# A change to a kernel

A Trainium2 kernel in raw Bass. Each change is traced through the code before it is run; then its result is given, and at the end why.

## The inputs

From the reference program:

~~~python
kernel_name = 'mk_adaln_attn_ffn_d1_seqx_r4_f3e687'
~~~

The reference program's inputs, by name, type and shape:

~~~text
x: float32 [4, 512, 512]
fside_BxSxS_0: float32 [4, 512, 512]
cond_512: float32 [4, 128]
L0_cond_w: float32 [512]
L0_cond_u: float32 [512]
L0_attn_Wq: float32 [512, 2048]
L0_attn_Wk: float32 [512, 2048]
L0_attn_Wv: float32 [512, 2048]
L0_attn_Wo: float32 [2048, 512]
L0_attn_betas: float32 [1, 16, 1, 128]
L0_cond2_w: float32 [512]
L0_cond2_u: float32 [512]
L0_ffn_W1: float32 [2048, 512]
L0_ffn_W2: float32 [512, 2048]
L0_ffn_W3: float32 [2048, 512]
~~~

## The kernel

This version passes the check below. Parts that the changes do not touch are left out, as marked.

~~~python
from contextlib import ExitStack
import concourse.bass as bass
from concourse import mybir
F32 = mybir.dt.float32
F32R = mybir.dt.float32r
ALU = mybir.AluOpType
ACT = mybir.ActivationFunctionType
AX_X = mybir.AxisListType.X
P = 128
NB = 4
T = 512
C = 512
NC = C // P
H = 16
SEG = 128
NSEG = T // SEG
NG = 8
NN = NB * NG
HID = 2048
SCALE = float(P) ** -0.5
RSQ = float(HID) ** -0.5
NEG = -3.0e38
NEAR_ONE = 1.0 - 2.0 ** -24
NRING = 6
VW = 144
NSTAGE = 4
class Passed:
    def __init__(self, e):
        self.e = e
        self.past = {}
    def wait_ge(self, sem, value):
        if value > self.past.get(sem.name, 0):
            self.past[sem.name] = value
            self.e.wait_ge(sem, value)
def seg(s):
    return slice(SEG * s, SEG * s + SEG)
TILES = [(i, b, c) for i, b, cs in ((0, 0, (0, 1, 2, 3)), (0, 1, (0, 1, 2, 3)), (1, 0, (0, 1, 2, 3)),
                                    (0, 2, (0, 1, 2, 3)), (1, 1, (0, 1)), (0, 3, (0, 1, 2, 3)), (1, 1, (2, 3)),
                                    (1, 2, (0, 1, 2, 3)), (1, 3, (0, 1, 2, 3))) for c in cs]
NT = len(TILES)
NA = 24
FIRSTS = [t for t, x in enumerate(TILES) if x[0] == 0]
SCAN = (("df", 1200), ("nf", 1200), ("er", 0), ("di", 80), ("ni", 80), ("db", 1200), ("mn", 420), ("nb", 1200),
        ("ek", 0), ("d2", 740), ("n2", 740), ("mu", 490), ("ekv", 0), ("d3", 690), ("eu", 0), ("rc0", 900),
        ("rc1", 900), ("euv", 0), ("rc2", 900), ("rc3", 900), ("oy", 740), ("yh", 0))
HADAMARD = (("load", 0), ("lv0", 1380), ("lv1", 1380), ("lv2", 1380), ("lv3", 1380), ("mult", 300), ("hi", 300),
            ("lo", 1250))
MODULATE = (("zload", 600), ("zsig", 600), ("t0", 690), ("t1", 690), ("t2", 690), ("t3", 690),
            ("z0", 0), ("z1", 0), ("z2", 0), ("z3", 0))
STEPS = [(name, t, cost) for t in range(4, NA) for name, cost in SCAN]
STEPS += [("hstart", 0, 3000)] + [(name, i - 1 if name == "mult" else i, cost) for i in range(8)
                                  for name, cost in HADAMARD if (name, i) != ("mult", 0)] + [("mult", 7, 300)]
STEPS += [(name, b, cost) for b in range(2) for name, cost in MODULATE]
NSLOT = 8
ROOM = (700, 1000, 1000, 1400, 900, 700, 900, 1000)
BURST_ROOM = (700, 900, 2200, 4500, 3600, 4800, 2900, 4400)
def is_burst(n):
    return n % 4 == 0 and n > 0
def shared_out():
    upto, at, left = {}, 0, 0
    for n in range(NN):
        for k in range(NSLOT):
            left = min(left, 0) + (BURST_ROOM if is_burst(n) else ROOM)[k]
            gate = k in (1, 2, 3)
            while at < len(STEPS) and left > 0:
                name, i, cost = STEPS[at]
                if name == "mult" and not gate:
                    break
                if name == "z0" and i == 1 and n < NN - 1:
                    break
                if name == "df" and TILES[i][:2] == (0, 2) and n < 7:
                    break
                if name == "df" and TILES[i][:2] == (0, 3) and n < 15:
                    break
                at += 1
                left -= cost
                if name == "mult":
                    break
            upto[n, k] = at
    return upto, at
UPTO, DONE = shared_out()
LATE = (("zload", 0), ("zsig", 0), ("zt", 690), ("zh", 0), ("zl", 690))
FSTEPS = [(name, t, cost) for t in range(NA, NT) for name, cost in SCAN + LATE]
FROOM = (1400, 1400, 1900, 1900)
LAST_ROOM = (3500, 3500, 3500, 3500)
def shared_out_ffn():
    upto, at, left = {}, 0, 0
    for u in range(17):
        for k in range(4):
            left = min(left, 0) + (FROOM if u else LAST_ROOM)[k]
            while at < len(FSTEPS) and left > 0:
                left -= FSTEPS[at][2]
                at += 1
            upto[u, k] = at
    assert at == len(FSTEPS)
    return upto
FUPTO = shared_out_ffn()
def weight_stream():
    stream = [("v", 0), ("k", 0), ("q", 0)]
    for n in range(NN):
        if n + 1 < NN:
            stream.append(("v", n + 1))
        if is_burst(n):
            stream += [("o", 8 * (n // 4 - 1) + i) for i in range(8)]
        if n + 1 < NN:
            stream += [("k", n + 1), ("q", n + 1)]
    stream += [("1", 0), ("3", 0)] + [("o", 8 * 7 + i) for i in range(8)] + [("2", 0)]
    for g in range(1, 2 * NG):
        stream += [("1", g), ("3", g), ("2", g)]
    return stream
STREAM = weight_stream()
PLACE = {x: i for i, x in enumerate(STREAM)}
NW = len(STREAM)
def places():
    slot, before, at = [], [], 0
    last = {}
    for i in range(NW):
        while STREAM[i][0] in "o2" and last.get(at % NRING) in (PLACE["1", 0], PLACE["3", 0]):
            at += 1
        slot.append(at % NRING)
        before.append(last.get(at % NRING, -1))
        last[at % NRING] = i
        at += 1
    return slot, before
SLOT, BEFORE = places()
def kept(i):
    kind, m = STREAM[i]
    return kind in "vkqo" and m < 8
def again(i):
    kind, m = STREAM[i]
    return kind in "vkqo" and m >= 8
def by_scalar(i):
    return STREAM[i][0] in "ovk132" or i < 3
SPLIT = [i for i in range(NW) if not again(i)]
NS = len(SPLIT)
SPLIT_NO = {i: k for k, i in enumerate(SPLIT)}
HI_A = [sum(2 for j in SPLIT if j < i and by_scalar(j)) for i in range(NW + 1)]
HI_P = [sum(2 for j in SPLIT if j < i and not by_scalar(j)) for i in range(NW + 1)]
def saves(slot, i):
    return sum(1 for j in range(i) if SLOT[j] == slot and kept(j))
def fetches(slot, i):
    return sum(1 for j in range(i) if SLOT[j] == slot and again(j))
def adaln_attn_ffn(nc, xT_d, fT_d, cond_d, wu_d, wq_d, wk_d, wv_d, wo_d, betas_d,
                   w1_d, w3_d, w2_d, ident_d, mask_d, had_d, out_d):
    beta_s = nc.dram_tensor("beta_s", [2, H, P], F32).ap()
    ratio_s = nc.dram_tensor("ratio_s", [NB, NC, P, T], F32).ap()
    x1_s = nc.dram_tensor("x1_s", [NB, P, NC, T], F32).ap()
    w2_s = nc.dram_tensor("w2_s", [8, P, 16, 64], F32).ap()
    high_s = {k: nc.dram_tensor(f"high_{k}", [8, P, 1024], F32).ap() for k in "vkqo"}
    low_s = {k: nc.dram_tensor(f"low_{k}", [8, P, 1024], F32).ap() for k in "vkqo"}
    weights_d = {"q": wq_d, "k": wk_d, "v": wv_d, "o": wo_d, "1": w1_d, "3": w3_d}
    with ExitStack() as ctx:
        def sb(stack, name, shape, dt=F32):
            return stack.enter_context(nc.sbuf_tensor(name, shape, dt))
        def sems(names):
            return [ctx.enter_context(nc.semaphore(n)) for n in names.split()]
        G = [ctx.enter_context(nc.psum_tensor(f"psG{i}", [P, 512], F32)) for i in range(2)]
        X = [ctx.enter_context(nc.psum_tensor(f"psX{i}", [P, 512], F32)) for i in range(2)]
        Y = [ctx.enter_context(nc.psum_tensor(f"psY{i}", [P, 512], F32)) for i in range(2)]
        Z = [ctx.enter_context(nc.psum_tensor(f"psZ{i}", [P, 512], F32)) for i in range(2)]
        yh = [sb(ctx, f"yh{i}", [P, NC, T], F32R) for i in range(2)]
        yl = [sb(ctx, f"yl{i}", [P, NC, T], F32R) for i in range(2)]
        wh = [sb(ctx, f"wh{i}", [P, 1024], F32R) for i in range(NRING)]
        wl = [sb(ctx, f"wl{i}", [P, 1024], F32R) for i in range(NRING)]
        stage = [sb(ctx, f"stage{i}", [P, 512]) for i in range(NSTAGE)]
        wu = sb(ctx, "wu", [P, 4, NC])
        ucut = sb(ctx, "ucut", [P, 2, NC])
        dec0 = sb(ctx, "dec0", [P, 2, NC])
        dec = sb(ctx, "dec", [P, NB, 2, NC])
        gain = sb(ctx, "gain", [P, NB, 2, NC])
        ends = sb(ctx, "ends", [P, 2, NB, 2, NC])
        last = sb(ctx, "last", [P, 2])
        tf = sb(ctx, "tf", [P, 4, NB])
        sb(ctx, "pad0", [P, 8])
        two = ExitStack()
        kx = [sb(two, f"kx{i}", [P, T]) for i in range(2)]
        EK, EKV, EU, EUV, NF, DF, ER, OY = (
            sb(two, n, [P, T]) for n in ("EK", "EKV", "EU", "EUV", "NF", "DF", "ER", "OY"))
        NBK = sb(two, "NBK", [P, T])
        DBK = sb(two, "DBK", [P, T])
        two.close()
        three = ExitStack()
        HA = [sb(three, f"HA{i}", [P, 1024]) for i in range(2)]
        HB, HO = (sb(three, n, [P, 1024]) for n in ("HB", "HO"))
        HH = sb(three, "HH", [P, 1024], F32R)
        HL = sb(three, "HL", [P, 1024], F32R)
        hadf = sb(three, "hadf", [P, P])
        had = sb(three, "had", [P, P], F32R)
        three.close()
        sg = [sb(ctx, f"sg{i}", [P, T]) for i in range(6)]
        rt = [sb(ctx, f"rt{i}", [P, T]) for i in range(2)]
        hh = [sb(ctx, "hh0", [P, 2, T], F32R)]
        hl = [sb(ctx, "hl0", [P, 2, T], F32R)]
        sb(ctx, "pad", [P, 512])
        one = ExitStack()
        xb = sb(one, "xb", [P, NC, T])
        ah = sb(one, "ah", [P, 16, 256], F32R)
        al = sb(one, "al", [P, 16, 256], F32R)
        qT = sb(one, "qT", [P, 2, T])
        kT = sb(one, "kT", [P, 2, T])
        sq = sb(one, "sq", [P, 2, T])
        sk = sb(one, "sk", [P, 2, T])
        v = [sb(one, f"v{i}", [P, NSEG, 2, VW]) for i in range(2)]
        vs = sb(one, "vs", [P, NSEG, 2, P])
        S = sb(one, "S", [P, 2, T])
        pT = sb(one, "pT", [P, 2, T])
        kn = sb(one, "kn", [P, 2, 3, P])
        t2 = sb(one, "t2", [P, 2, 3, P])
        mem = sb(one, "mem", [P, 2, VW])
        mem0 = sb(one, "mem0", [P, VW])
        delta = sb(one, "delta", [P, 2, VW])
        bet = sb(one, "bet", [P, 256])
        omb = sb(one, "omb", [P, 256])
        etmp = [sb(one, f"etmp{i}", [P, T]) for i in range(2)]
        ident = sb(one, "ident", [P, P])
        mask = sb(one, "mask", [P, P])
        st = sb(one, "st", [P, 4, 2, NSEG])
        rz = sb(one, "rz", [P, 2, 2])
        one.close()
        x = sb(ctx, "x", [P, 2, NC, T])
        zh2 = sb(ctx, "zh2", [P, NC, T], F32R)
        zl2 = sb(ctx, "zl2", [P, NC, T], F32R)
        zh3 = sb(ctx, "zh3", [P, NC, T], F32R)
        kx2 = [sb(ctx, f"kx2{i}", [P, T]) for i in range(2)]
        EK2, EKV2, EU2, EUV2, NF2, DF2, OY2, NBK2, DBK2 = (
            sb(ctx, n, [P, T]) for n in ("EK2", "EKV2", "EU2", "EUV2", "NF2", "DF2", "OY2", "NBK2", "DBK2"))
        sb(ctx, "pad2", [P, 576])
        hh += [sb(ctx, "hh1", [P, 2, T], F32R)]
        hl += [sb(ctx, "hl1", [P, 2, T], F32R)]
        zl3 = sb(ctx, "zl3", [P, NC, T], F32R)
        ZS = [sb(ctx, f"ZS{i}", [P, T]) for i in range(2)]
        zh = yh + [zh2, zh3]
        zl = yl + [zl2, zl3]
        d_cb, d_wu, d_bt, d_id, d_mk, d_om, d_be, d_had, d_ho = sems(
            "d_cb d_wu d_bt d_id d_mk d_om d_be d_had d_ho")
        d_b = sems("d_b0 d_b1")
        d_h = sems("d_h0 d_h1")
        d_o = sems("d_o0 d_o1")
        d_zs = sems("d_zs0 d_zs1")
        d_kx = sems("d_kx0 d_kx1")
        d_er = sems("d_er0 d_er1 d_er2 d_er3")
        d_w = sems("d_w0 d_w1 d_w2 d_w3")
        d_keep = sems("d_keep0 d_keep1 d_keep2 d_keep3 d_keep4 d_keep5")
        d_back = sems("d_back0 d_back1 d_back2 d_back3 d_back4 d_back5")
        d_xb = sems("d_xb0 d_xb1 d_xb2 d_xb3")
        d_x1 = sems("d_x10 d_x11 d_x12 d_x13")
        d_rs = sems("d_rs0 d_rs1 d_rs2 d_rs3")
        d_sg = sems("d_sg0 d_sg1 d_sg2 d_sg3")
        d_rt = sems("d_rt0 d_rt1")
        d_x = sems("d_xx0 d_xx1 d_xx2 d_xx3")
        pe_kt, pe_s, pe_u, pe_am, pe_pt, pe_pv, pe_at = sems("pe_kt pe_s pe_u pe_am pe_pt pe_pv pe_at")
        pe_v, pe_k, pe_q, pe_o, pe_h, pe_1, pe_3, pe_2 = sems("pe_v pe_k pe_q pe_o pe_h pe_1 pe_3 pe_2")
        a_c, a_bt, a_ek, a_eu, a_er, a_yh, a_wh = sems("a_c a_bt a_ek a_eu a_er a_yh a_wh")
        a_kn, a_p, a_v, a_kc, a_km, a_ke, a_qc, a_qm, a_qe, a_pt, a_at = sems(
            "a_kn a_p a_v a_kc a_km a_ke a_qc a_qm a_qe a_pt a_at")
        a_had, a_h, a_ho, a_zs, a_zh, a_f, a_hh = sems("a_had a_h a_ho a_zs a_zh a_f a_hh")
        v_c, v_bt, v_one, v_mn, v_mu, v_nf, v_nb, v_df, v_db, v_ni, v_n2, v_di, v_d2, v_d3, v_rc, v_oy = sems(
            "v_c v_bt v_one v_mn v_mu v_nf v_nb v_df v_db v_ni v_n2 v_di v_d2 v_d3 v_rc v_oy")
        v_mr, v_mx, v_mem, v_rz, v_dl, v_t2, v_rd, v_jn, v_al, v_sk, v_sq, v_v, v_xb = sems(
            "v_mr v_mx v_mem v_rz v_dl v_t2 v_rd v_jn v_al v_sk v_sq v_v v_xb")
        v_lv, v_hl, v_zt, v_zl, v_f1, v_f3, v_x = sems("v_lv v_hl v_zt v_zl v_f1 v_f3 v_x")
        p_wh, p_wl, p_ekv, p_euv, p_er, p_yl, p_vs, p_zl, p_hl = sems(
            "p_wh p_wl p_ekv p_euv p_er p_yl p_vs p_zl p_hl")
        def ring(i):
            return wh[SLOT[i]], wl[SLOT[i]]
        def wait_split(w, i):
            if again(i):
                w.wait_ge(d_back[SLOT[i]], 32 * fetches(SLOT[i], i + 1))
                return
            if by_scalar(i):
                w.wait_ge(a_wh, HI_A[i + 1])
            else:
                w.wait_ge(p_wh, HI_P[i + 1])
            w.wait_ge(p_wl, 2 * SPLIT_NO[i] + 2)
        def wait_used(w, i):
            if i < 0:
                return
            if kept(i):
                w.wait_ge(d_keep[SLOT[i]], 32 * saves(SLOT[i], i + 1))
            kind, m = STREAM[i]
            if kind == "v":
                w.wait_ge(pe_v, 2 * m + 2)
            elif kind == "k":
                w.wait_ge(pe_k, 2 * m + 2)
            elif kind == "q":
                w.wait_ge(pe_q, 2 * m + 2)
            elif kind == "o":
                w.wait_ge(pe_o, m + 1)
            elif kind == "1":
                w.wait_ge(pe_1, 4 * m + 4)
            elif kind == "3":
                w.wait_ge(pe_3, 4 * m + 4)
            else:
                w.wait_ge(pe_2, 8 * m + 8)
        def halves(i, half):
            s = stage[(2 * SPLIT_NO[i] + half) % NSTAGE]
            hi, lo = ring(i)
            if STREAM[i][0] == "2":
                return (hi[:, :].rearrange("p (a n d) -> p n a d", a=2, n=8)[:, 4 * half:4 * half + 4],
                        lo[:, :].rearrange("p (a n d) -> p n a d", a=2, n=8)[:, 4 * half:4 * half + 4],
                        s[:, :].rearrange("p (n a d) -> p n a d", n=4, a=2))
            return hi[:, 512 * half:512 * half + 512], lo[:, 512 * half:512 * half + 512], s[:, :]
        set2 = (NF2[:, :], DF2[:, :], NBK2[:, :], DBK2[:, :], EU2[:, :], EUV2[:, :])
        sets = [(NF[:, :], DF[:, :], NBK[:, :], DBK[:, :], EU[:, :], EUV[:, :]),
                (qT[:, 0, :], qT[:, 1, :], sq[:, 0, :], sq[:, 1, :], kT[:, 0, :], kT[:, 1, :])]
        ers = [ER[:, :], etmp[0][:, :], etmp[1][:, :], pT[:, 0, :]]
        def set_of(t):
            return set2 if t >= NA else sets[t % 2 if t < 4 else 0]
        def ek_of(t):
            return EK2 if t >= NA else EK
        def ekv_of(t):
            return EKV2 if t >= NA else EKV
        def kx_of(t):
            return (kx2 if t >= NA else kx)[t % 2]
        def oy_of(t):
            return OY2 if t >= NA else OY
        def after(t):
            return t + 1 if t + 1 != NA else NT
        def er_of(t):
            return ers[t] if t < 4 else ER[:, :]
        def er_count(t):
            return sum(1 for f in FIRSTS if f <= t)
        def er_sem(t):
            return (d_er[t], 16) if t < 4 else (d_er[0], 16 * (er_count(t) - 3))
        cb = S[:, 0, :]
        bt = S[0:H, 1, 0:P]
        ffn = [(NG * half + g, b) for half in range(2) for g in range(NG) for b in (2 * half, 2 * half + 1)]
        NU = len(ffn)
        downs = [Y[0], Y[1], Z[0], Z[1]]
        def bank_of(u, k):
            return ([X[0], X[1], G[0], G[1]] if u == 1 else [G[0], G[1], X[0], X[1]])[k]
        def hid(k):
            return sg[4 + k if k < 2 else k % 6]
        def wait_hid(w, k):
            if k >= 2:
                w.wait_ge(p_zl, 8)
            if k in (4, 5):
                w.wait_ge(p_hl, k - 3)
            elif k >= 8:
                w.wait_ge(p_hl, k - 5)
        def wait_attention(w):
            w.wait_ge(pe_at, 2 * NN)
            w.wait_ge(p_vs, 2 * NN)
            w.wait_ge(v_t2, 6 * NN)
        def tensor(e):
            w = Passed(e)
            def three(out, lh, ll, rh, rl, first, last, check=False):
                e.matmul(out, lh, rh, start=first, stop=False, skip_group_check=check)
                e.matmul(out, lh, rl, start=False, stop=False, skip_group_check=check)
                return e.matmul(out, ll, rh, start=False, stop=last, skip_group_check=check)
            def wait_y(b):
                w.wait_ge(a_yh, 4 * b + 4)
                w.wait_ge(p_yl, 4 * b + 4)
            def chunk(c):
                for kind, j in (("v", 0), ("v", 1), ("k", 0), ("k", 1), ("q", 0), ("q", 1)):
                    hi, lo = ring("vkq".index(kind))
                    wait_split(w, "vkq".index(kind))
                    w.wait_ge(a_yh, c + 1)
                    w.wait_ge(p_yl, c + 1)
                    if kind == "v":
                        for p in range(2):
                            rows = slice(256 * j + 128 * p, 256 * j + 128 * p + 128)
                            cols = slice(256 * c, 256 * c + 256)
                            m = three(G[j][:, 256 * p:256 * p + 256], yh[0][:, c, rows], yl[0][:, c, rows],
                                      hi[:, cols], lo[:, cols], c == 0 and p == 0, c == NC - 1, True)
                        if c == NC - 1:
                            m.then_inc(pe_v, 1)
                    else:
                        cols = slice(256 * c + 128 * j, 256 * c + 128 * j + 128)
                        m = three((X if kind == "k" else Y)[j][:, :], hi[:, cols], lo[:, cols], yh[0][:, c, :],
                                  yl[0][:, c, :], c == 0, c == NC - 1, True)
                        if c == NC - 1:
                            m.then_inc(pe_k if kind == "k" else pe_q, 1)
            def v_part(n, half, part):
                b, i = n // NG, PLACE["v", n]
                hi, lo = ring(i)
                if part == 0:
                    wait_split(w, i)
                    wait_y(b)
                    if n == 1:
                        w.wait_ge(v_v, half + 1)
                    else:
                        w.wait_ge(a_qm, 2 * (n - 1) + half + 1)
                rows = slice(256 * half + 128 * part, 256 * half + 128 * part + 128)
                for c in range(NC):
                    cols = slice(256 * c, 256 * c + 256)
                    m = three(G[half][:, 256 * part:256 * part + 256], yh[b % 2][:, c, rows], yl[b % 2][:, c, rows],
                              hi[:, cols], lo[:, cols], c == 0, c == NC - 1)
                if part == 1:
                    m.then_inc(pe_v, 1)
            def kq_part(n, kind, j, part):
                b, i = n // NG, PLACE[kind, n]
                hi, lo = ring(i)
                if part == 0:
                    wait_split(w, i)
                    if kind == "q":
                        w.wait_ge(a_km, 2 * n + j + 1)
                    elif is_burst(n - 1):
                        w.wait_ge(v_xb, 4 * ((n - 1) // 4 - 1) + j + 3)
                    else:
                        w.wait_ge(a_v, 2 * n + j - 1)
                for c in (0, 1) if part == 0 else (2, 3):
                    cols = slice(256 * c + 128 * j, 256 * c + 128 * j + 128)
                    m = three(G[j][:, :], hi[:, cols], lo[:, cols], yh[b % 2][:, c, :], yl[b % 2][:, c, :],
                              c == 0, c == NC - 1)
                if part == 1:
                    m.then_inc(pe_k if kind == "k" else pe_q, 1)
            def wo(m, dc):
                if dc == 0:
                    w.wait_ge(a_at, 8 * m + 8)
                    w.wait_ge(v_al, 8 * m + 8)
                if dc >= 2:
                    w.wait_ge(v_xb, 4 * m + dc - 1)
                elif m < 7:
                    w.wait_ge(a_v, 2 * (4 * m + 5) + dc - 1)
                else:
                    w.wait_ge(v_f3, 2)
                for half in range(2):
                    at = PLACE["o", 8 * m + 2 * dc + half]
                    hi, lo = ring(at)
# ... lines 421 to 426 left out
            def turn_k(n):
                w.wait_ge(d_id, 16)
                for j in range(2):
                    w.wait_ge(v_sk, 2 * n + j + 1)
                    if n == 0:
                        w.wait_ge(a_qm, j + 1)
                    else:
                        w.wait_ge(a_pt, 2 * (n - 1) + j + 1)
                    for s in range(3):
                        m = e.transpose(Y[j][:, seg(s)], sk[:, j, seg(s)], ident[:, :])
                    m.then_inc(pe_kt, 1)
            def scores(n):
                for j in range(2):
                    w.wait_ge(a_kc, 2 * n + j + 1)
                    w.wait_ge(a_qc, 2 * n + j + 1)
                    if n == 0:
                        w.wait_ge(a_km, j + 1)
                    else:
                        w.wait_ge(v_jn, 8 * (n - 1) + 7 + j)
                    for s in range(NSEG):
                        m = e.matmul(X[j][:, seg(s)], qT[:, j, seg(s)], kT[:, j, seg(s)], start=True, stop=True)
                    m.then_inc(pe_s, 1)
# ... lines 449 to 465 left out
            def recall(n, s):
                for j in range(2):
                    w.wait_ge(v_mem, 6 * n + 2 * (s - 1) + j + 1)
                    if s == 1:
                        w.wait_ge(v_sq, 2 * n + j + 1)
                    if s < 3:
                        e.matmul(Z[j][:, 0:129], sk[:, j, seg(s)], mem[:, j, 0:P + 1], start=True, stop=True)
                    e.matmul(Z[j][:, 129:258], sq[:, j, seg(s)], mem[:, j, 0:P + 1],
                             start=True, stop=True).then_inc(pe_am, 1)
            def turn_p(n):
                for j in range(2):
                    w.wait_ge(a_p, 2 * n + j + 1)
                    w.wait_ge(a_kn, 2 * n + j + 1)
                    w.wait_ge(v_al, 2 * (n - 1) + j + 1)
                    for s in range(NSEG):
                        m = e.transpose(Y[j][:, seg(s)], S[:, j, seg(s)], ident[:, :])
                    m.then_inc(pe_pt, 1)
            def pv(n):
                for j in range(2):
                    w.wait_ge(a_pt, 2 * n + j + 1)
                    w.wait_ge(a_ho, a_ho_now[0])
                    w.wait_ge(p_vs, 2 * n + 2)
                    w.wait_ge(v_mx, 2 * n + j + 1)
                    for s in range(NSEG):
                        m = e.matmul(X[j][:, seg(s)], pT[:, j, seg(s)], vs[:, s, j, :], start=True, stop=True)
                    m.then_inc(pe_pv, 1)
            def turn_att(n):
                for j in range(2):
                    w.wait_ge(v_jn, 8 * n + 7 + j)
                    if n + 1 < NN:
                        w.wait_ge(a_kn, 2 * (n + 1) + j + 1)
                    for s in range(NSEG):
                        m = e.transpose(Y[j][:, seg(s)], pT[:, j, seg(s)], ident[:, :])
                    m.then_inc(pe_at, 1)
            def hadamard(n, i):
                w.wait_ge(a_had, 1)
                w.wait_ge(a_h, i + 1)
                w.wait_ge(v_hl, i + 1)
                for j in range(2):
                    w.wait_ge(v_mr, 2 * n + j + 1)
                    w.wait_ge(a_ho, 2 * i)
                    cut = slice(512 * j, 512 * j + 512)
                    e.matmul(X[j][:, :], had[:, :], HH[:, cut], start=True, stop=False)
                    e.matmul(X[j][:, :], had[:, :], HL[:, cut], start=False, stop=True).then_inc(pe_h, 1)
                a_ho_now[0] = 2 * i + 2
            a_ho_now = [0]
            at = [0]
            def behind(n, k):
                for name, i, _ in STEPS[at[0]:UPTO[n, k]]:
                    if name == "mult":
                        hadamard(n, i)
                at[0] = UPTO[n, k]
# ... lines 518 to 635 left out
        def vector(e):
            w = Passed(e)
            at = [4 * 0]
            def mn(t):
                if t >= NT:
                    return
                w.wait_ge(d_kx[t % 2], 16 * (t // 2 + 1))
                w.wait_ge(v_df, t)
                w.wait_ge(p_ekv, t)
                if t == NA:
                    wait_attention(w)
                e.tensor_scalar(ek_of(t)[:, :], kx_of(t)[:, :], 30.0, None, ALU.min).then_inc(v_mn, 1)
            def mu(t):
                if t >= NT:
                    return
                i, b, c = TILES[t]
                w.wait_ge(d_kx[t % 2], 16 * (t // 2 + 1))
                w.wait_ge(v_c, 6)
                w.wait_ge(v_n2, t if t >= 4 else t - 1)
                w.wait_ge(v_d2, t if t >= 4 else t - 1)
                e.tensor_scalar(set_of(t)[4], kx_of(t)[:, :], ucut[:, i, c:c + 1], None,
                                ALU.min).then_inc(v_mu, 1)
# ... lines 658 to 730 left out
            def low_w2(i):
                w.wait_ge(a_h, i + 1)
                w.wait_ge(pe_h, 2 * i)
                e.tensor_tensor(HL[:, :], HA[i % 2][:, :], HH[:, :], ALU.subtract).then_inc(v_hl, 1)
            def z_times(b, c):
                w.wait_ge(a_zs, 4 * b + c + 1)
                w.wait_ge(d_rt[c % 2], 16 * (2 * b + c // 2 + 1))
                e.tensor_tensor(sg[c][:, :], sg[c][:, :], rt[c % 2][:, :], ALU.mult).then_inc(v_zt, 1)
            def behind(n, k):
                for name, i, _ in STEPS[at[0]:UPTO[n, k]]:
                    if name[:2] == "lv":
                        level(i, int(name[2]))
                    elif name == "lo":
                        low_w2(i)
                    elif name in ("t0", "t1", "t2", "t3"):
                        z_times(i, int(name[1]))
                    elif name in ("nf", "nb", "df", "db", "mn", "mu", "ni", "n2", "di", "d2", "d3", "rc0", "rc1",
                                  "rc2", "rc3", "oy"):
                        scan(i, name)
                at[0] = UPTO[n, k]
            def z_late(t, name):
                _, b, c = TILES[t]
                if name == "zt":
                    w.wait_ge(v_oy, t + 1)
                    w.wait_ge(a_zs, 4 * b + c + 1)
                    e.tensor_tensor(ZS[t % 2][:, :], ZS[t % 2][:, :], OY2[:, :], ALU.mult).then_inc(v_zt, 1)
                elif name == "zl":
                    w.wait_ge(a_zh, 4 * b + c + 1)
                    e.tensor_tensor(zl[b][:, c, :], ZS[t % 2][:, :], zh[b][:, c, :], ALU.subtract).then_inc(v_zl, 1)
            def behind_ffn(u, k):
                for name, t, _ in FSTEPS[late[0]:FUPTO.get((u, k), late[0])]:
                    if name in ("zt", "zl"):
                        z_late(t, name)
                    elif name not in ("er", "ek", "ekv", "eu", "euv", "yh", "zload", "zsig", "zh"):
                        scan(t, name)
                late[0] = FUPTO.get((u, k), late[0])
# ... lines 767 to 780 left out
            def memory(n, s):
                for j in range(2):
                    w.wait_ge(pe_u, 6 * n + 2 * s + j + 1)
                    if s == 0:
                        w.wait_ge(v_one, 1)
                        w.wait_ge(pe_am, 6 * (n - 1) + 4 + j + 1)
                    else:
                        w.wait_ge(v_mem, 6 * n + 2 * (s - 1) + j + 1)
                    e.tensor_tensor(mem[:, j, 0:P + 1], Z[j][:, 258:387],
                                    mem0[:, 0:P + 1] if s == 0 else mem[:, j, 0:P + 1],
                                    ALU.add).then_inc(v_mem, 1)
# ... lines 792 to 807 left out
            def sums(n):
                w.wait_ge(a_p, 2 * n + 2)
                e.reciprocal(st[:, 3, :, :], st[:, 2, :, :]).then_inc(v_rd, 1)
            def join(n, s):
                for j in range(2):
                    w.wait_ge(pe_pv, 2 * n + j + 1)
                    w.wait_ge(v_rd, n + 1)
                    if s == 0:
                        e.tensor_scalar(pT[:, j, seg(0)], X[j][:, seg(0)], st[:, 3, j, 0:1], None,
                                        ALU.mult).then_inc(v_jn, 1)
                    else:
                        w.wait_ge(v_t2, 6 * n + 2 * (s - 1) + j + 1)
                        e.scalar_tensor_tensor(pT[:, j, seg(s)], X[j][:, seg(s)], st[:, 3, j, s:s + 1],
                                               t2[:, j, s - 1, :], ALU.mult, ALU.add).then_inc(v_jn, 1)
            def low_att(n):
                for j in range(2):
                    h = 2 * (n % 4) + j
                    w.wait_ge(a_at, 2 * n + j + 1)
                    e.tensor_tensor(al[:, :, 32 * h:32 * h + 32], Y[j][:, :].rearrange("p (s j) -> p j s", j=16),
                                    ah[:, :, 32 * h:32 * h + 32], ALU.subtract).then_inc(v_al, 1)
            def sigma(n, kind, j):
                src, dst = (kT, sk) if kind == "k" else (qT, sq)
                w.wait_ge(a_kc if kind == "k" else a_qc, 2 * n + j + 1)
                w.wait_ge(a_ke if kind == "k" else a_qe, 2 * n + j + 1)
                if kind == "k":
                    w.wait_ge(pe_am, 6 * (n - 1) + 2 + j + 1)
                else:
                    w.wait_ge(pe_am, 6 * (n - 1) + 4 + j + 1)
                e.scalar_tensor_tensor(dst[:, j, :], src[:, j, :], 1.0, etmp[j][:, :], ALU.add,
                                       ALU.max).then_inc(v_sk if kind == "k" else v_sq, 1)
            def add_wo(m, dc):
                b, half = m // 2, m % 2
                w.wait_ge(pe_o, 8 * m + 2 * dc + 2)
                w.wait_ge(d_xb[b], 16 if b == 0 else 64)
                src = G[dc % 2][:, 0:256].rearrange("p (h s r) -> p h s r", h=8, s=4)
                dst = xb[:, dc, :].rearrange("p (s h r) -> p h s r", s=4, h=16)[:, 8 * half:8 * half + 8]
                e.tensor_tensor(dst, dst, src, ALU.add).then_inc(v_xb, 1)
            def gate(u, j, kind, bank):
                k = 2 * u + j
                if kind == "1":
                    w.wait_ge(a_f, k + 1)
                    e.tensor_tensor(hid(k)[:, :], bank[:, :],
                                    hid(k)[:, :], ALU.mult).then_inc(v_f1, 1)
                else:
                    w.wait_ge(pe_3, k + 1)
                    w.wait_ge(v_f1, k + 1)
                    e.tensor_tensor(hid(k)[:, :], bank[:, :],
                                    hid(k)[:, :], ALU.mult).then_inc(v_f3, 1)
# ... lines 856 to 871 left out
            def gains():
                w.wait_ge(v_c, 10)
                flat = [t.rearrange("p b i c -> p (b i c)") for t in (dec[:, :, :, :], gain[:, :, :, :],
                                                                      ends[:, 0, :, :, :], ends[:, 1, :, :, :])]
                e.tensor_scalar(flat[1], flat[0], -1.0, 1.0, ALU.mult, ALU.add).then_inc(v_c, 1)
                w.wait_ge(v_c, 11)
                e.scalar_tensor_tensor(flat[1], flat[0], 1.0, flat[1], ALU.add, ALU.mult).then_inc(v_c, 1)
                w.wait_ge(v_c, 12)
                e.reciprocal(flat[3], flat[1]).then_inc(v_c, 1)
                w.wait_ge(v_c, 13)
                e.tensor_tensor(flat[2], flat[0], flat[3], ALU.mult).then_inc(v_c, 1)
            HEAD = ("di", "db", "mn", "ni", "nb", "d2", "n2", "mu")
            TAIL = ("d3", "rc0", "rc1", "rc2", "rc3", "oy")
# ... lines 885 to 998 left out
        def wait_oy_free(w, t):
            if t == 0:
                return
            i, b, c = TILES[t - 1]
            if i == 0:
                w.wait_ge(a_yh, er_count(t - 1))
                w.wait_ge(p_yl, er_count(t - 1))
            elif t - 1 < NA:
                w.wait_ge(d_rs[b], 16 * (c + 1))
            else:
                w.wait_ge(v_zt, 4 * b + c + 1)
        def scalar(e):
# ... lines 1011 to 1013 left out
            def split_hi(upto):
                while split[0] < min(upto, NW):
                    i = split[0]
                    split[0] += 1
                    if again(i) or not by_scalar(i):
                        continue
                    wait_used(w, BEFORE[i])
                    for half in range(2):
                        L = 2 * SPLIT_NO[i] + half
                        hi, lo, raw = halves(i, half)
                        w.wait_ge(d_w[L % NSTAGE], 16 * (L // NSTAGE + 1))
                        e.activation(hi, raw, ACT.Copy).then_inc(a_wh, 1)
            def exp_k(t):
                if t < NT:
                    w.wait_ge(v_mn, t + 1)
                    e.activation(ek_of(t)[:, :], ek_of(t)[:, :], ACT.Exp).then_inc(a_ek, 1)
            def exp_u(t):
                if t < NT:
                    i, b, c = TILES[t]
                    eu = set_of(t)[4]
                    w.wait_ge(v_mu, t + 1)
                    e.activation(eu, eu, ACT.Exp, bias=wu[:, 2 * i + 1, c:c + 1]).then_inc(a_eu, 1)
            def exp_r(t):
                if TILES[t][0] == 0:
                    sem, value = er_sem(t)
                    w.wait_ge(sem, value)
                    e.activation(er_of(t), er_of(t), ACT.Exp, scale=-1.0).then_inc(a_er, 1)
            def load_k(t):
                if 2 <= t < NT:
                    _, b, c = TILES[t]
                    w.wait_ge(p_ekv, t - 1)
                    w.wait_ge(p_euv, t - 1)
                    if t >= NA:
                        wait_attention(w)
                    e.dma_start(kx_of(t)[:, :], fT_d[b, :, c, :]).then_inc(d_kx[t % 2], 16)
            def load_r(t):
                after = [f for f in FIRSTS if f > t]
                if TILES[t][0] == 0 and after and t > 2:
                    _, b, c = TILES[after[0]]
                    w.wait_ge(v_d3, t + 1)
                    e.dma_start(ER[:, :], xT_d[b, :, c, :]).then_inc(d_er[0], 16)
            def high_y(t):
                i, b, c = TILES[t]
                if i == 0:
                    w.wait_ge(v_oy, t + 1)
                    if b >= 2:
                        w.wait_ge(pe_q, 2 * NG * (b - 1))
                    e.activation(yh[b % 2][:, c, :], OY[:, :], ACT.Copy).then_inc(a_yh, 1)
            def high_w2(i):
                if i == 0:
                    w.wait_ge(d_had, 16)
                    e.activation(had[:, :], hadf[:, :], ACT.Copy).then_inc(a_had, 1)
                w.wait_ge(v_lv, 8 * i + 8)
                w.wait_ge(pe_h, 2 * i)
                e.activation(HH[:, :], HA[i % 2][:, :], ACT.Copy).then_inc(a_h, 1)
            def load_w2(i):
                if i < 7:
                    w.wait_ge(v_hl, i)
                    if i == 0:
                        w.wait_ge(v_oy, NA)
                        w.wait_ge(a_yh, 16)
                        w.wait_ge(p_yl, 16)
                        w.wait_ge(d_rs[1], 64)
                    e.dma_start(HA[(i + 1) % 2][:, :], w2_d[i + 1].rearrange("p a d -> p (a d)")).then_inc(
                        d_h[(i + 1) % 2], 16)
            def out_w2(i):
                for j in range(2):
                    cut = slice(512 * j, 512 * j + 512)
                    w.wait_ge(pe_h, 2 * i + j + 1)
                    w.wait_ge(d_ho, 16 * i)
                    e.activation(HO[:, cut], X[j][:, :], ACT.Copy, scale=RSQ).then_inc(a_ho, 1)
            def z_sigmoid(b):
                for c in range(NC):
                    w.wait_ge(d_sg[c], 16 * (b + 1))
                    e.activation(sg[c][:, :], sg[c][:, :], ACT.Sigmoid).then_inc(a_zs, 1)
            def z_high(b, c):
                w.wait_ge(v_zt, 4 * b + c + 1)
                w.wait_ge(pe_q, 2 * NG * (3 + b))
                e.activation(zh[b][:, c, :], sg[c][:, :], ACT.Copy).then_inc(a_zh, 1)
# ... lines 1093 to 1136 left out
            def copy_kq(n, kind, j, bank):
                w.wait_ge(pe_k if kind == "k" else pe_q, 2 * n + j + 1)
                w.wait_ge(pe_s, 2 * (n - 1) + j + 1)
                e.activation((kT if kind == "k" else qT)[:, j, :], bank[:, :], ACT.Copy).then_inc(
                    a_kc if kind == "k" else a_qc, 1)
            def exp_kq(n, kind, j, bank):
                if kind == "k":
                    w.wait_ge(v_sq, 2 * (n - 1) + j + 1)
                else:
                    w.wait_ge(v_sk, 2 * n + j + 1)
                e.activation(etmp[j][:, :], bank[:, :], ACT.Relu, scale=-1.0).then_inc(
                    a_km if kind == "k" else a_qm, 1)
                w.wait_ge(a_km if kind == "k" else a_qm, 2 * n + j + 1)
                e.activation(etmp[j][:, :], etmp[j][:, :], ACT.Exp, scale=-1.0).then_inc(
                    a_ke if kind == "k" else a_qe, 1)
            def copy_v(n, h):
                w.wait_ge(pe_v, 2 * n + h + 1)
                w.wait_ge(pe_u, 6 * (n - 2) + 6)
                w.wait_ge(p_vs, 2 * (n - 1))
                e.activation(v[n % 2][:, 2 * h:2 * h + 2, :, 0:P],
                             G[h][:, :].rearrange("p (t h d) -> p t h d", t=2, h=2), ACT.Copy).then_inc(a_v, 1)
            def copy_kn(n):
                for j in range(2):
                    w.wait_ge(pe_kt, 2 * n + j + 1)
                    w.wait_ge(pe_u, 6 * (n - 1) + 4 + j + 1)
                    e.activation(kn[:, j, :, :], Y[j][:, 0:384].rearrange("p (s k) -> p s k", s=3),
                                 ACT.Copy).then_inc(a_kn, 1)
            def exp_s(n, j):
                w.wait_ge(v_mx, 2 * n + j + 1)
                w.wait_ge(v_rd, n)
                for s in range(NSEG):
                    m = e.activation(S[:, j, seg(s)], S[:, j, seg(s)], ACT.Exp, bias=st[:, 1, j, s:s + 1],
                                     scale=SCALE, accum_out=st[:, 2, j, s:s + 1])
                m.then_inc(a_p, 1)
            def copy_pt(n):
                for j in range(2):
                    w.wait_ge(pe_pt, 2 * n + j + 1)
                    w.wait_ge(pe_at, 2 * (n - 1) + j + 1)
                    e.activation(pT[:, j, :], Y[j][:, :], ACT.Copy).then_inc(a_pt, 1)
            def high_att(n):
                for j in range(2):
                    h = 2 * (n % 4) + j
                    w.wait_ge(pe_at, 2 * n + j + 1)
                    w.wait_ge(pe_o, 8 * (n // 4))
                    e.activation(ah[:, :, 32 * h:32 * h + 32], Y[j][:, :].rearrange("p (s j) -> p j s", j=16),
                                 ACT.Copy).then_inc(a_at, 1)
            def load_beta(n):
                g = n % NG
                w.wait_ge(d_b[0], 16)
                w.wait_ge(v_t2, 6 * n)
                e.dma_start(bet[:, :], beta_s[0, 2 * g:2 * g + 2, :].rearrange("(o h) d -> o (h d)", o=1).to_broadcast(
                    [P, 256])).then_inc(d_be, 16)
            def load_ombeta(n):
                g = n % NG
                w.wait_ge(d_b[1], 16)
                w.wait_ge(p_vs, 2 * n)
                e.dma_start(omb[:, :], beta_s[1, 2 * g:2 * g + 2, :].rearrange("(o h) d -> o (h d)", o=1).to_broadcast(
                    [P, 256])).then_inc(d_om, 16)
            def keep_x1(b):
                w.wait_ge(v_xb, 8 * b + 8)
                for dc in range(NC):
                    e.dma_start(x1_s[b, :, dc, :], xb[:, dc, :]).then_inc(d_x1[b], 16)
            def sigmoid(u, j, bank):
                k = 2 * u + j
                w.wait_ge(pe_1, k + 1)
                wait_hid(w, k)
                e.activation(hid(k)[:, :], bank[:, :], ACT.Sigmoid).then_inc(a_f, 1)
            def high_h(u, j):
                k = 2 * u + j
                w.wait_ge(v_f3, k + 1)
                w.wait_ge(pe_2, 4 * (u - 1))
                if u == 1:
                    wait_attention(w)
                e.activation(hh[u % 2][:, j, :], hid(k)[:, :], ACT.Copy).then_inc(a_hh, 1)
# ... lines 1211 to 1340 left out
        def gpsimd(e):
# ... lines 1342 to 1344 left out
            def split_w(upto):
                while split[0] < min(upto, NW):
# ... lines 1347 to 1351 left out
                    for half in range(2):
                        L = 2 * SPLIT_NO[i] + half
# ... lines 1354 to 1361 left out
            def ekv(t):
                if t < NT:
                    w.wait_ge(a_ek, t + 1)
                    w.wait_ge(v_nf, t)
                    e.tensor_tensor(ekv_of(t)[:, :], ek_of(t)[:, :], kx_of(t)[:, :], ALU.mult).then_inc(p_ekv, 1)
            def euv(t):
                if t < NT:
                    w.wait_ge(a_eu, t + 1)
                    w.wait_ge(v_n2, t if t >= 4 else t - 1)
                    eu, ev = set_of(t)[4:6]
                    e.tensor_tensor(ev, eu, kx_of(t)[:, :], ALU.mult).then_inc(p_euv, 1)
            def one_more(t):
                if TILES[t][0] == 0:
                    er = er_of(t)
                    w.wait_ge(a_er, er_count(t))
                    e.tensor_scalar(er, er, 1.0, 1.0, ALU.mult, ALU.add).then_inc(p_er, 1)
            def low_y(t):
                i, b, c = TILES[t]
                if i == 0:
                    w.wait_ge(a_yh, er_count(t))
                    e.tensor_tensor(yl[b % 2][:, c, :], OY[:, :], yh[b % 2][:, c, :], ALU.subtract).then_inc(p_yl, 1)
            def z_low(b, c):
                w.wait_ge(a_zh, 4 * b + c + 1)
                e.tensor_tensor(zl[b][:, c, :], sg[c][:, :], zh[b][:, c, :], ALU.subtract).then_inc(p_zl, 1)
# ... lines 1386 to 1398 left out
            def behind_ffn(u, k):
                for name, t, _ in FSTEPS[late[0]:FUPTO.get((u, k), late[0])]:
                    if name == "ekv":
                        ekv(t + 1)
                    elif name == "euv":
                        euv(t + 1)
                late[0] = FUPTO.get((u, k), late[0])
            late = [0]
            def scale_v(n):
                for j in range(2):
                    if n == 0:
                        w.wait_ge(v_v, 2)
                    else:
                        w.wait_ge(a_v, 2 * n)
                    w.wait_ge(d_om, 16 * (n + 1))
                    w.wait_ge(pe_pv, 2 * n)
                    e.tensor_tensor(vs[:, :, j, :], v[n % 2][:, :, j, 0:P],
                                    omb[:, 128 * j:128 * j + 128].rearrange("p (a d) -> p a d", a=1).to_broadcast(
                                        [P, NSEG, P]), ALU.mult).then_inc(p_vs, 1)
            def low_h(u, j):
                k = 2 * u + j
                w.wait_ge(a_hh, k + 1)
                e.tensor_tensor(hl[u % 2][:, j, :], hid(k)[:, :], hh[u % 2][:, j, :], ALU.subtract).then_inc(p_hl, 1)
# ... lines 1422 to 1490 left out
        def sync(e):
# ... lines 1492 to 1495 left out
            def load_half(i, half):
                kind, m = STREAM[i]
                L = 2 * SPLIT_NO[i] + half
# ... lines 1499 to 1527 left out
            def keep(upto):
                while save[0] < min(upto, NW):
                    i = save[0]
                    save[0] += 1
                    if kept(i):
                        kind, m = STREAM[i]
                        wait_split(w, i)
                        hi, lo = ring(i)
                        e.dma_start(high_s[kind][m], hi[:, :].bitcast(F32)).then_inc(d_keep[SLOT[i]], 16)
                        e.dma_start(low_s[kind][m], lo[:, :].bitcast(F32)).then_inc(d_keep[SLOT[i]], 16)
            def ratio(b, c):
                w.wait_ge(v_zt, 4 * b + c - 1)
                e.dma_start(rt[c % 2][:, :], ratio_s[b, c]).then_inc(d_rt[c % 2], 16)
            def z_load(b):
                w.wait_ge(d_rs[b], 64)
                w.wait_ge(d_x1[b], 64)
                w.wait_ge(d_ho, 16 * 8)
                w.wait_ge(p_zl, 4 * b)
                for c in range(NC):
                    e.dma_start(sg[c][:, :], x1_s[b, :, c, :]).then_inc(d_sg[c], 16)
                for c in range(NC):
                    ratio(b, c)
# ... lines 1550 to 1568 left out
            def fetch_x(b):
                w.wait_ge(d_x1[b - 1], 64)
                for dc in range(NC):
                    e.dma_start(xb[:, dc, :], xT_d[b, :, dc, :]).then_inc(d_xb[b], 16)
# ... lines 1573 to 1620 left out
            def load_x(b):
                w.wait_ge(d_x1[b], 64)
                if b >= 2:
                    w.wait_ge(d_o[b % 2], 64)
                else:
                    w.wait_ge(v_xb, 32)
                    w.wait_ge(d_x1[3], 64)
                e.dma_start(x[:, b % 2, :, :], x1_s[b]).then_inc(d_x[b], 16)
            def behind_ffn(u, k):
                for name, t, _ in FSTEPS[late[0]:FUPTO.get((u, k), late[0])]:
                    if name == "zload":
                        _, b, c = TILES[t]
                        w.wait_ge(d_x1[b], 64)
                        w.wait_ge(v_xb, 32)
                        w.wait_ge(v_zl, t - NA - 1)
                        e.dma_start(ZS[t % 2][:, :], x1_s[b, :, c, :]).then_inc(d_zs[t % 2], 16)
                late[0] = FUPTO.get((u, k), late[0])
# ... lines 1638 to 1667 left out
_OUT = (NB, P, NC, T)
def kernel(x, fside_BxSxS_0, cond_512, L0_cond_w, L0_cond_u, L0_attn_Wq, L0_attn_Wk, L0_attn_Wv, L0_attn_Wo,
# ... lines 1670 to 1673 left out
    def fresh(a):
        return np.ascontiguousarray(a)
    def channels(a):
        a = np.asarray(a).reshape(NB, T, NC, P)
        return fresh(a.transpose(0, 3, 2, 1))
    def columns(w):
        a = np.asarray(w).reshape(NC, P, NG, 256)
        return fresh(a.transpose(2, 1, 0, 3)).reshape(NG, P, 2, 512)
# ... lines 1682 to 1699 left out
    args = [nc.dram_tensor("in_" + k, list(a.shape), F32, kind="ExternalInput").ap() for k, a in arrays.items()]
    args.append(nc.dram_tensor("out_0", list(_OUT), F32, kind="ExternalOutput").ap())
# ... lines 1702 to 1706 left out
~~~

## The check

Each version is built for the chip and then run in the instruction-level simulator with its race detector on. The run must end, and the outputs must be finite and agree with the reference within bounds. A version can fail by a data race, a semaphore race, a deadlock, NaN or inf, wrong values, a read of memory that it has not written, or a refusal by the build. The simulator fills memory that was never written with NaN and refuses most reads of bytes that still belong to an earlier tile.

## Change 1, to the kernel above

~~~diff
--- before.py
+++ after.py
@@ -160,8 +160,10 @@
         Z = [ctx.enter_context(nc.psum_tensor(f"psZ{i}", [P, 512], F32)) for i in range(2)]
         yh = [sb(ctx, f"yh{i}", [P, NC, T], F32R) for i in range(2)]
         yl = [sb(ctx, f"yl{i}", [P, NC, T], F32R) for i in range(2)]
+        sb(ctx, "pad3", [P, 8])
         wh = [sb(ctx, f"wh{i}", [P, 1024], F32R) for i in range(NRING)]
         wl = [sb(ctx, f"wl{i}", [P, 1024], F32R) for i in range(NRING)]
+        sb(ctx, "pad4", [P, 8])
         stage = [sb(ctx, f"stage{i}", [P, 512]) for i in range(NSTAGE)]
         wu = sb(ctx, "wu", [P, 4, NC])
         ucut = sb(ctx, "ucut", [P, 2, NC])
@@ -194,8 +196,10 @@
         sb(ctx, "pad", [P, 512])
         one = ExitStack()
         xb = sb(one, "xb", [P, NC, T])
+        sb(one, "pad5", [P, 8])
         ah = sb(one, "ah", [P, 16, 256], F32R)
         al = sb(one, "al", [P, 16, 256], F32R)
+        sb(one, "pad6", [P, 8])
         qT = sb(one, "qT", [P, 2, T])
         kT = sb(one, "kT", [P, 2, T])
         sq = sb(one, "sq", [P, 2, T])
~~~

### Trace

1. The diff, hunk by hunk.
 - Hunk 1: `pad3`, 32 bytes per partition, between `yl` and `wh`. `pad4`, 32 bytes, between `wl` and `stage`.
 - Hunk 2, in stack `one`: `pad5`, 32 bytes, between `xb` and `ah`. `pad6`, 32 bytes, between `al` and `qT`.
 No instruction, semaphore, PSUM bank or index changes. Only addresses move.

2. Does it fit?
 - Permanent head before the change: `yh`, `yl` 32768; rings 49152; `stage` 8192; small tensors 64+32+32+128+128+256+8+64+32 = 744. Total 90856.
 - `sg` 12288, `rt` 4096, `hh0` and `hl0` 8192, `pad` 2048 give 26624, reaching 117480.
 - Stack `one`: 8192 + 32768 + 16384 + 9216 + 12288 + 6144 + 2880 + 2048 + 4096 + 1024 + 128 + 16 = 95184. The total is 212664.
 - Four pads add 128: 212792. The Trainium skill's page "SBUF — State Buffer" gives about 208 KiB usable, which is 212992. Almost nothing remains, less still if `last` and `rz` round up to 32. It fits on this count, narrowly. The later layout adds 86272 to the base and is far below.

3. Do `pad3` and `pad4` change an overlap? Everything behind them, including `two`, `three`, `sg` and `one`, moves by the same amount. `three` occupies 25600 bytes and `sg` through `pad` 26624 bytes from the same start, as before. No relation changes. The new names `pad3` to `pad6` collide with none of `pad`, `pad0`, `pad2`. This closes.

4. `pad5` and `pad6` sit inside `one`, which `one.close()` releases. `x`, `zh2` and the rest then reuse its bytes and have no such pads. Offsets from the start of `one`:
 - Old: `xb` 0–8192, `ah` 8192–24576, `al` 24576–40960, `qT` from 40960.
 - New: `ah` 8224–24608, `al` 24608–40992, `qT` from 41024.
 - Later tensors, unmoved: `x` 0–16384, `zh2` –24576, `zl2` –32768, `zh3` –40960, `kx2[0]` 40960–43008, `kx2[1]` –45056, `EK2` –47104.
 Two new pairs arise: `ah` with the first 32 bytes of `zl2`, and `al` with the first 32 bytes of `kx2[0]`.

5. Is `ah` with `zl2` ordered? `zl2` is written by `z_late(t, "zl")`, after `a_zh`, behind the `zt` product, which needs `ZS` loaded. The `zload` step waits `w.wait_ge(v_xb, 32)`. Each `add_wo` waits `pe_o`, so 32 adds mean all output projections have read `ah`. This closes through `v_xb`.

6. Is `al` with `kx2[0]` ordered? Bytes 40960–40992 are now `al[:, 15, 248:256]`.
 - Writer: `low_att(n)` with h = 2*(n%4)+j writes columns 32h to 32h+32, so h=7 covers 224–255. For n=31, j=1 that is the 64th `v_al` increment, issued after `a_at` reaches 64.
 - Reader: `wo(7, dc)`, gated by `w.wait_ge(a_at, 64)` and `w.wait_ge(v_al, 64)`. For dc=0 and 1 it also waits `v_f3` 2, so these matmuls run after the first FFN gates. Its matmul lines are left out, but the `v_al` wait and the `ah`/`al` pair show what it consumes.
 - New writer: `load_k(24)`, since TILES index 24 is even and NA is 24, so `kx_of(24)` is `kx2[0]`. It waits `p_ekv` 23, `p_euv` 23 and `wait_attention`: `pe_at` 64, `p_vs` 64, `v_t2` 192.

7. Does any of those waits imply that `al` is finished? `pe_at` 64 says the last transposes into Y ended; `low_att(31)` reads that result afterwards. `p_vs` and `v_t2` belong to earlier work of the head. None implies `v_al` 64 or `pe_o` 64. Before the change the waits sufficed, because `kx2` began exactly at `qT`, which attention itself has finished with.

8. Could the scalar queue's position save it? The call sites are in left-out lines (`behind_ffn`, kernel). Printed facts: FSTEPS is shared out from u=0 with LAST_ROOM, and `STREAM` puts `("1", 0), ("3", 0)` before the last eight `o` weights, so late scan work begins around the last projection. `load_k` carries `wait_attention`, whereas the `zload` step waits `v_xb` explicitly. Only a position behind `keep_x1(3)`, with its `v_xb` 32, would order it, and no printed line supports that.

9. Remaining shifts: `qT` to `v` move 64 bytes under `kx2`, `EK2` and the late scan sets, whose first writes follow `wait_attention`. `hh1` is guarded by `wait_attention` at u == 1. `ZS` 82176–86272 still meets `t2`, `mem` and `mem0`, behind `v_xb`. The early `sets` and `ers` move with `one` and keep their distance to `xb` users. No further fault appears.

10. Ranking: the DMA of `load_k(24)` into `kx2[0]` against `wo(7, ...)` on the 32 shared bytes comes first, as an unordered access. Values would be corrupted only as a consequence. The narrow space total is a lesser risk, and the unseen call site is the main doubt. The forecast is a data race.

Verdict before the run: it fails with a data race (chance of passing: 14 in 100).

### Result

The version failed with a data race.

~~~text
RaceCondition: Single-core race (core 0)
READ(al) without proper synchronization with prior op WRITE(kx20) that updates d_kx0 to 208, but this READ only waited on d_kx0 >= 192. The prior op is SDMA packets on HWDGE queue of Activation (qActDynamicHW) engines 0,1,2,3,4,5,6,7,8,9,10,11,12,13,14,15 (#117 on engine 0).
Prior Instruction I-18357 : ACT DMACopy wait:S[p_euv]>=23 out=[dt.float32@kx20_set:[[512, 128], [1, 512]]] in=[dt.float32@in_fT_set+524288:[[2048, 128], [1, 512]]] queue=qActDynamicHW mode=Copy oob_is_err=True cce_op=AluOpType.bypass single_packet=False ant_dge_precooked=True  update:S[d_kx0]+=16
Current Instruction I-7999 :  PE Matmult out=[dt.float32@psG0_set:[[512, 128], [1, 256]]] in=[dt.float32r@al_set+3840:[[4096, 128], [1, 256]], dt.float32r@wh5_set+896:[[1024, 128], [1, 128]]] start_tensor_calc=False stop_tensor_calc=False tile_size=(128, 128) tile_position=(0, 0) 
~~~

## Trying a fix

Steps 6 and 7 found it: `d_kx0` 208 is the thirteenth load into `kx2[0]`, that is `load_k(24)`, and `al_set+3840` is the row `al[:, 15, :]` whose tail it overwrites. `kx2` must again start where `qT` starts, 64 bytes later.

~~~diff
--- before.py
+++ after.py
@@ -226,4 +226,5 @@
         zl2 = sb(ctx, "zl2", [P, NC, T], F32R)
         zh3 = sb(ctx, "zh3", [P, NC, T], F32R)
+        sb(ctx, "pad7", [P, 16])
         kx2 = [sb(ctx, f"kx2{i}", [P, T]) for i in range(2)]
         EK2, EKV2, EU2, EUV2, NF2, DF2, OY2, NBK2, DBK2 = (
~~~

`pad7` takes offsets 40960 to 41024, so `kx2[0]` starts with `qT` and every later tensor regains its old overlap. The four pads stay. The later layout grows to 86336 bytes, below the 95248 of stack `one`, so the peak does not grow. The remaining new pair, the last 32 bytes of `ah` under `zl2`, sits behind the `v_xb` wait that already protects `al` there. That pair is the only doubt. Chance of passing: 94 in 100.

The patched version passed the check.

The run confirms that the 64-byte gap clears the overlap; the patched version was not run on a chip. It cures the fault by layout, adds no wait, keeps all four pads and costs 64 bytes of the later layout, not of the peak. Two readings need correction: 208 is not "the thirteenth load into `kx2[0]`" but the thirteenth counted on `d_kx0`, and the first into `kx2[0]`. "must again start" is too strong: 32 bytes clear `al`.

## Why change 1 failed

Tensors laid over a closed stack share bytes with the tensors below, so in every new pair the later tensor's first write must be ordered after the old tensor's last read and write. `wait_attention` covers `qT`, not `al`. In the first kernel `al` ended exactly where `kx2[0]` began, so no order was needed there.

A chip would be exposed too: the Trainium skill's page "Trainium Architecture — The Big Picture" calls unsynchronised concurrent access to the same memory a real hazard.

The trace in hindsight. The forecast was right, and steps 6 and 7 decided it. Step 4 is false in "Two new pairs arise": `qT` at 41024–45120 now also meets `EK2`, which starts at 45056, and in the same way `kT` meets `EU2` (49152), `sq` meets `NF2` (53248) and `sk` meets `OY2` (57344); step 9 covers them only as a general shift. The patched version removes these pairs too. Step 9 is false in "The early `sets` and `ers` move with `one` and keep their distance": `ER` and the first of the `sets` lie in stack `two`, and the second of the `sets`, in `qT`, `sq` and `kT`, lies 64 bytes further from `xb` than before.

Step 8 is false in "Only a position behind `keep_x1(3)`": `wait_used` for an `o` weight also waits `w.wait_ge(pe_o, m + 1)` on the scalar queue, and a late enough one would order it too. Step 8 rested on left-out call sites and guessed when the late work starts. The result settles that doubt, and the build accepting the layout settles the space doubt of step 2.

To carry over. When a pad or a size changes in a closed stack, or among the tensors that reuse its bytes, recompute both layouts from the common start and check that each newly overlapping pair is ordered, directly or through a chain of waits, behind the old tensor's last read and write.
